# A change to a kernel

A Trainium2 kernel in raw Bass. Each change is traced through the code before it is run; then its result is given, and at the end why.

## The inputs

From the reference program:

~~~python
kernel_name = 'mk_decoder_preln_d1_seqx_r2_9893c3'
~~~

The reference program's inputs, by name, type and shape:

~~~text
x: float32 [8, 512, 512]
ctx_1024: float32 [8, 512, 512]
L0_attn_queries: float32 [4, 128, 512]
L0_attn_combiners: float32 [4, 512, 128]
L0_xattn_Wq: float32 [512, 512]
L0_xattn_bq: float32 [512]
L0_xattn_Wk: float32 [512, 512]
L0_xattn_bk: float32 [512]
L0_xattn_Wv: float32 [512, 512]
L0_xattn_bv: float32 [512]
L0_ffn_router_w: float32 [512, 16]
L0_ffn_router_b: float32 [16]
L0_ffn_w_gate: float32 [16, 512, 704]
L0_ffn_w_up: float32 [16, 512, 704]
L0_ffn_w_down: float32 [16, 704, 512]
L0_ffn_sw_gate: float32 [512, 704]
L0_ffn_sw_up: float32 [512, 704]
L0_ffn_sw_down: float32 [704, 512]
~~~

## The kernel

This version passes the check below. Parts that the changes do not touch are left out, as marked.

~~~python
from contextlib import ExitStack
import concourse.bass as bass
from concourse import mybir
F32 = mybir.dt.float32
F32R = mybir.dt.float32r
BF16 = mybir.dt.bfloat16
I32 = mybir.dt.int32
U32 = mybir.dt.uint32
ALU = mybir.AluOpType
ACT = mybir.ActivationFunctionType
AX_X = mybir.AxisListType.X
P = 128
B, S, D = 8, 512, 512
NT = S // P
NC = D // P
H = NC
N = B * S
E, K, F = 16, 2, 704
CAP = -(-5 * N * K // (4 * E))
ET = CAP // P
NSLOT = E * ET
FC = -(-F // P)
FH = F - (FC - 1) * P
GU = 2 * (FC - 1) + 1
WC = GU + FC
PAD = CAP
EPS = 1e-5
SCALE = float(D) ** -0.5
BANKS = 8
ROWS = 98
XS = 3
def three_pass(pe, out, parts):
    last = None
    todo = []
    for lh, ll, rh, rl in parts:
        todo += [(lh, rh), (lh, rl), (ll, rh)]
    for i, (left, right) in enumerate(todo):
        last = pe.matmul(out, left, right, start=(i == 0), stop=(i == len(todo) - 1))
    return last
def build(nc, a):
    Y = nc.dram_tensor("tokens_normed", (N + PAD, D), F32, kind="Internal").ap()
    YT = nc.dram_tensor("tokens_normed_T", (2, B, D, S), F32, kind="Internal").ap()
    slots = nc.dram_tensor("slots", (E * CAP, 2), F32, kind="Internal").ap()
    with ExitStack() as ctx:
        def sb(name, shape, dt):
            return ctx.enter_context(nc.sbuf_tensor(name, shape, dt))
        base, _ = nc.bump_sbuf(ROWS * D * 4)
        placed = []
        def at(row, shape, dt=F32):
            placed.append(row)
            return nc.alloc_sbuf_tensor_at(f"buffer{len(placed)}", [P] + shape, dt, offset=base + int(row * D * 4))
        shared = {
            "ident": sb("ident", [P, P], F32),
# ... lines 54 to 56 left out
            "ps": [ctx.enter_context(nc.psum_tensor(f"ps{i}", [P, 512], F32)) for i in range(BANKS)],
        }
        attn = phase1(nc, ctx, a, Y, YT, shared, at)
        phase2(nc, ctx, a, Y, YT, shared, at, attn)
def phase1(nc, ctx, a, Y, YT, shared, at):
    out = a["out"]
    ident, slot_list, slots = shared["ident"], shared["slot_list"], shared["slots"]
    ps = shared["ps"]
    def sb(name, shape, dt):
        return ctx.enter_context(nc.sbuf_tensor(name, shape, dt))
    def sem(name):
        return ctx.enter_context(nc.semaphore(name))
    BANK = {"Y1T": (0, 1, 2, 3), "V": (4, 5, 6, 7), "Y2T": (0, 1, 2, 3), "LP": (0,), "LX": (0,), "Q": (4, 5, 6, 7),
            "G": (1,), "YT": (2, 3, 4, 5), "T": (6, 7, 0, 1), "SC": (2, 3, 4, 5), "X": (6,), "M": (7,),
            "PT": (0, 1, 2, 3), "A": (5, 6, 7, 0), "PV": (1, 2, 3, 4),
            "W": (5, 6, 7, 0), "KR": (4,), "QB": (2,)}
    LAST_BANK = {"Y2T": (5, 6, 7, 4), "LP": (4,), "LX": (4,), "X": (5,)}
    def bank_of(step, b, i=0):
        return ps[(LAST_BANK if b == B - 1 and step in LAST_BANK else BANK)[step][i]]
    s_mm = {k: ctx.enter_context(nc.semaphore(f"s_mm_{k}")) for k in BANK}
    s_ev = {k: ctx.enter_context(nc.semaphore(f"s_ev_{k}")) for k in BANK}
    def filled(eng, step, b, i=0):
        eng.wait_ge(s_mm[step], len(BANK[step]) * b + i + 1)
    def drained(eng, step, b, i=0):
        if 0 <= b < B:
            eng.wait_ge(s_ev[step], len(BANK[step]) * b + i + 1)
    WH, WL = at(22, [NC, D], F32R), at(26, [NC, D], F32R)
    VWH, VWL = at(30, [NC, D], F32R), at(34, [NC, D], F32R)
    QT = at(0, [H, H, P])
    CT = at(4, [H, H * P])
    key_row, bv_all = at(50, [D]), at(51, [D])
    rw = sb("rw", [P, NC, E], F32)
    rwp = sb("rwp", [P, NC, P], F32R)
    logits_T = sb("logits_T", [P, S], F32)
    rb_all = sb("rb_all", [P, E], F32)
    bias_col = sb("bias_col", [P, 2 * NC], F32)
    qbias = sb("qbias", [P, 2 * NC + 1], F32)
    before = sb("before", [P, P], BF16)
    ones = sb("ones", [P, P], BF16)
    iota_e = sb("iota_e", [P, E], F32)
    pairs = sb("pairs", [P, B, K, NT, 2], F32)
    slot_u = sb("slot_u", [P, B, K, NT], U32)
    magic, flip = sb("magic", [P, NT], I32), sb("flip", [P, NT], I32)
# ... lines 100 to 103 left out
    G = at(12, [H * P])
    M = at(13, [H * P])
    y1h, y1l = at(68, [NC, S], F32R), at(72, [NC, S], F32R)
    qh, ql = at(52, [NC, S], F32R), at(56, [NC, S], F32R)
    wk_raw = at(52, [NC, D])
    wq_raw, wv_raw = at(88, [NC, D]), at(84, [NC, D])
    krow_products = at(56, [NT, D])
    craw = at(14, [NC, S])
    ch, cl = at(60, [NC, S], F32R), at(64, [NC, S], F32R)
    vh, vl = at(76, [NT, D], F32R), at(80, [NT, D], F32R)
    prob = at(88, [NT, S])
    y2h = at(88, [NC, S], F32R)
    y2l_rows = [at(8, [NC, S], F32R)] * (B - 2) + [at(38, [NC, S], F32R), at(52, [NC, S], F32R)]
    def y2l(b):
        return y2l_rows[b]
    ph, pl = y1h, y1l
    y2 = at(84, [NT, D])
    stats = sb("stats", [P, NT, 6], F32)
    mv = sb("mv", [P, NT, 2], F32)
    veps, rt = sb("veps", [P, NT], F32), sb("rt", [P, NT], F32)
    rstd = [sb(f"rstd{k}", [P, NT], F32) for k in range(3)]
    shift = [sb(f"shift{k}", [P, NT], F32) for k in range(3)]
# ... lines 126 to 144 left out
    s_ch, s_cl = sem("s_ch"), sem("s_cl")
    s_vh = sem("s_vh")
    s_qh, s_nb, s_ph = sem("s_qh"), sem("s_nb"), sem("s_ph")
    s_y2, s_base, s_xb = sem("s_y2"), sem("s_base"), sem("s_xb")
    s_stat = [sem(f"s_stat{k}") for k in range(3)]
    s_krow = sem("s_krow")
    s_lg, s_le, s_pick = sem("s_lg"), sem("s_le"), sem("s_pick")
    s_pair, s_empty, s_scat = sem("s_pair"), sem("s_empty"), sem("s_scat")
    s_fill = sem("s_fill")
    s_out, s_yout, s_ytout = sem("s_out"), sem("s_yout"), sem("s_ytout")
    s_zero, s_pad = sem("s_zero"), sem("s_pad")
    s_y2h, s_rwz, s_rw = sem("s_y2h"), sem("s_rwz"), sem("s_rw")
    s_dve = sem("s_dve")
    s_cnt = sem("s_cnt")
    def sync(sp):
        def load_x(b):
            if b >= XS:
                sp.wait_ge(s_out, 16 * (b - XS + 1))
            sp.dma_start(x[b % XS][:], a["x"][b].rearrange("(t p) d -> p t d", p=P)).then_inc(s_x[b % XS], 16)
        for dst, src in ((bias_col[:, 0:NC], a["bq"].rearrange("(c p) -> p c", p=P)),
                         (bias_col[:, NC:2 * NC], a["bk"].rearrange("(c p) -> p c", p=P)),
                         (bv_all[:], a["bv"].partition_broadcast(P)),
                         (rb_all[:], a["rb"].partition_broadcast(P)),
                         (rw[:], a["rw"].rearrange("(c p) e -> p c e", p=P))):
            with nc.allow_non_contiguous_dma(reason="a few columns of biases"):
                sp.dma_start(dst, src).then_inc(s_small, 16)
        for j in range(NC):
            rows = slice(j * P, (j + 1) * P)
            sp.dma_start(wq_raw[:, j, :], a["WqT"][rows, :]).then_inc(s_wqk[j], 16)
            sp.dma_start(wk_raw[:, j, :], a["WkT"][rows, :]).then_inc(s_wqk[j], 16)
            if j == NC - 2:
                load_x(0)
        sp.dma_start(wv_raw[:], a["Wv"].rearrange("(c p) n -> p c n", p=P)).then_inc(s_wv, 16)
        sp.dma_start(CT[:], a["CT"]).then_inc(s_w, 16)
        sp.dma_start(QT[:], a["QT"]).then_inc(s_w, 16)
        def step(name, b):
            if name == "C":
                if b >= 1:
                    sp.wait_ge(s_cl, NC * b)
                sp.dma_start(craw[:], a["ctxT"][b].rearrange("(c p) k -> p c k", p=P)).then_inc(s_c, 16)
                if b == 0:
                    for first in range(1, XS):
                        load_x(first)
            if name == "Y2T":
                sp.wait_ge(s_y2h, NC * (b + 1))
                sp.dma_start(YT[0, b].rearrange("(c p) s -> p c s", p=P), y2h[:].bitcast(F32)).then_inc(s_ytout, 16)
                drained(sp, "Y2T", b, NC - 1)
                sp.dma_start(YT[1, b].rearrange("(c p) s -> p c s", p=P), y2l(b)[:].bitcast(F32)).then_inc(s_ytout, 16)
            if name == "PV":
                rows = slice(b * S, (b + 1) * S)
                sp.wait_ge(s_y2, NT * (b + 1))
                sp.wait_ge(s_yout, 16 * b)
                sp.dma_start(Y[rows, :].rearrange("(t p) d -> p t d", p=P), y2[:]).then_inc(s_yout, 16)
                sp.wait_ge(s_base, NT * (b + 1))
                sp.wait_ge(s_out, 16 * b)
                sp.dma_start(out[rows, :].rearrange("(t p) d -> p t d", p=P), x[b % XS][:]).then_inc(s_out, 16)
                if b + XS < B:
                    load_x(b + XS)
        return step
    def gpsimd(pool):
        n_pool = [0]
        def link(ins):
            n_pool[0] += 1
            ins.then_inc(s_pool, 1)
            pool.wait_ge(s_pool, n_pool[0])
        link(pool.memset(ident[:], 0.0))
        pool.affine_select(out=ident[:], in_=ident[:], compare_op=ALU.not_equal, fill=1.0, base=0,
                           pattern=[[-1, P]], channel_multiplier=1).then_inc(s_const, 1)
        link(pool.memset(before[:], 1.0))
        pool.affine_select(out=before[:], in_=before[:], compare_op=ALU.is_gt, fill=0.0, base=0,
                           pattern=[[1, P]], channel_multiplier=-1).then_inc(s_const, 1)
        pool.memset(ones[:], 1.0).then_inc(s_const, 1)
        pool.memset(rwp[:].bitcast(F32), 0.0).then_inc(s_rwz, 1)
        pool.memset(count[:], 0.0).then_inc(s_const, 1)
        pool.memset(flip[:], -1)
        pool.memset(eps_col[:], EPS)
        pool.memset(magic[:], 0x5F3759E0).then_inc(s_const, 1)
        pool.iota(iota_e[:], [[1, E]], 0, 0, True).then_inc(s_const, 1)
        for k in range(K):
            pool.iota(pairs[:, :, k, :, 0].bitcast(I32), [[S, B], [P, NT]], 0, 1).then_inc(s_const, 1)
        pool.memset(vh[:, 0, :].bitcast(F32), 0.0).then_inc(s_zero, 1)
        pool.wait_ge(s_zero, 1)
        for dst in (Y, out):
            pool.dma_start(dst[N:N + PAD, :].rearrange("(t p) d -> p t d", p=P),
                           vh[:, 0, :].bitcast(F32).unsqueeze(1).to_broadcast([P, PAD // P, D])).then_inc(s_pad, 16)
        pool.wait_ge(s_pad, 32)
        pool.memset(slot_list[:, :, 1], 0.0).then_inc(s_empty, 1)
# ... lines 232 to 235 left out
        def step(name, b):
            if name == "C":
                if b >= 1:
                    filled(pool, "SC", b - 1, NT - 1)
                for c in range(NC):
                    pool.wait_ge(s_ch, NC * b + c + 1)
                    pool.tensor_tensor(cl[:, c, :], craw[:, c, :], ch[:, c, :].bitcast(F32),
                                       ALU.subtract).then_inc(s_cl, 1)
            if name == "PV":
                for t in range(NT):
# ... lines 246 to 263 left out
    def scalar(act):
        def copy(dst, src):
            return act.activation(dst, src, ACT.Copy)
        def normalise(k, dst, b, done):
            act.wait_ge(s_stat[k], b + 1)
            for t in range(NT):
                act.activation(dst[:, t, :], x[b % XS][:, t, :], ACT.Identity, bias=shift[k][:, t:t + 1],
                               scale=rstd[k][:, t:t + 1]).then_inc(done, 1)
        def normalise_x2(b):
            if b >= 1:
                act.wait_ge(s_yout, 16 * b)
                act.wait_ge(s_base, NT * b)
                filled(act, "Y2T", b - 1, NC - 1)
            normalise(2, y2, b, s_y2)
        def step(name, b):
            if name == "LN0":
                if b >= 1:
                    filled(act, "Y1T", b - 1, NC - 1)
                    act.wait_ge(s_krow, b)
                normalise(0, y, b, s_y0)
            if name == "T":
                for q in range(H):
                    filled(act, "T", b, q)
                    bank = bank_of("T", b, q)
                    copy(y[:, q, :], bank[:]).then_inc(s_ev["T"], 1)
            if name == "M":
                filled(act, "M", b)
                bank = bank_of("M", b, 0)
                copy(M[:], bank[:]).then_inc(s_ev["M"], 1)
            if name == "LN1":
                filled(act, "M", b)
                normalise(1, y, b, s_y1)
            if name == "LN2" and b == B - 1:
                normalise_x2(b)
            if name == "WV":
                act.wait_ge(s_small, 16 * 5)
                act.wait_ge(s_rwz, 1)
                copy(rwp[:, :, 0:E], rw[:]).then_inc(s_rw, 1)
                act.wait_ge(s_wv, 16)
                for c in range(NC):
                    copy(VWH[:, c, :], wv_raw[:, c, :]).then_inc(s_wh, 1)
            if name == "INIT":
                for c in range(NC):
                    filled(act, "W", 0, c)
                    bank = bank_of("W", b, c)
                    copy(WH[:, c, :], bank[:]).then_inc(s_whi, 1)
            if name == "Y1T":
                for c in range(NC):
                    filled(act, "Y1T", b, c)
                    bank = bank_of("Y1T", b, c)
                    copy(y1h[:, c, :], bank[:]).then_inc(s_y1h, 1)
            if name == "Y2T":
                for c in range(NC):
                    filled(act, "Y2T", b, c)
                    bank = bank_of("Y2T", b, c)
                    copy(y2h[:, c, :], bank[:]).then_inc(s_y2h, 1)
            if name == "LP":
                filled(act, "LP", b)
                bank = bank_of("LP", b)
                copy(logits_T[:], bank[:]).then_inc(s_ev["LP"], 1)
            if name == "L1":
                act.wait_ge(s_lg, b + 1)
                for t in range(NT):
                    act.activation(lg[:, t, :], lg[:, t, :], ACT.Exp, bias=lmax[:, t:t + 1],
                                   accum_out=lsum[:, t:t + 1]).then_inc(s_le, 1)
            if name == "Q":
                for c in range(NC):
                    filled(act, "Q", b, c)
                    bank = bank_of("Q", b, c)
                    act.activation(qh[:, c, :], bank[:], ACT.Identity, bias=qbias[:, 2 * c:2 * c + 1])\
                       .then_inc(s_qh, 1)
            if name == "G":
                if b >= 2:
                    act.wait_ge(s_ytout, 32 * (b - 1))
                filled(act, "G", b)
                bank = bank_of("G", b, 0)
                copy(G[:], bank[:]).then_inc(s_ev["G"], 1)
                for c in range(NC):
                    filled(act, "YT", b, c)
                    bank = bank_of("YT", b, c)
                    copy(yT[:, c, :], bank[:]).then_inc(s_ev["YT"], 1)
            if name == "SC":
                if b >= 1:
                    act.wait_ge(s_ytout, 32 * b)
                for t in range(NT):
                    act.wait_ge(s_nb, NT * b + t + 1)
                    filled(act, "SC", b, t)
                    bank = bank_of("SC", b, t)
                    act.activation(prob[:, t, :], bank[:], ACT.Exp, bias=nbias[:, t:t + 1],
                                         scale=SCALE, accum_out=rsum[:, t:t + 1]).then_inc(s_ev["SC"], 1)
            if name == "PT":
                for c in range(NT):
                    filled(act, "PT", b, c)
                    bank = bank_of("PT", b, c)
                    copy(ph[:, c, :], bank[:]).then_inc(s_ph, 1)
            if name == "C":
                act.wait_ge(s_c, 16 * (b + 1))
                if b >= 1:
                    filled(act, "SC", b - 1, NT - 1)
                for c in range(NC):
                    copy(ch[:, c, :], craw[:, c, :]).then_inc(s_ch, 1)
            if name == "V":
                for t in range(NT):
                    filled(act, "V", b, t)
                    bank = bank_of("V", b, t)
                    copy(vh[:, t, :], bank[:]).then_inc(s_vh, 1)
                    if t == 1 and b >= 1:
                        normalise_x2(b - 1)
        return step
    def vector(dve):
        n_dve = [0]
        def link(ins):
            n_dve[0] += 1
            ins.then_inc(s_dve, 1)
            dve.wait_ge(s_dve, n_dve[0])
        def inverse_deviation(k):
            link(dve.tensor_tensor(veps[:], mv[:, :, 1], eps_col[:].to_broadcast([P, NT]), ALU.add))
            link(dve.scalar_tensor_tensor(rstd[k][:].bitcast(I32), veps[:].bitcast(I32), 1, flip[:],
                                          ALU.logical_shift_right, ALU.bitwise_xor))
            link(dve.tensor_tensor(rstd[k][:].bitcast(I32), rstd[k][:].bitcast(I32), magic[:], ALU.add))
            for _ in range(3):
                link(dve.tensor_tensor(rt[:], rstd[k][:], rstd[k][:], ALU.mult))
                link(dve.scalar_tensor_tensor(rt[:], rt[:], -0.5, veps[:], ALU.mult, ALU.mult))
                link(dve.scalar_tensor_tensor(rstd[k][:], rt[:], 1.5, rstd[k][:], ALU.add, ALU.mult))
        def statistics(b, t):
            return dve.bn_stats(stats[:, t, :], x[b % XS][:, t, :])
        def deviations(k, b, used, counted=False):
            if not counted:
                for t in range(NT):
                    last = statistics(b, t)
                link(last)
            for t in range(NT):
                last = dve.bn_aggr(mv[:, t, :], stats[:, t, :])
            link(last)
            dve.wait_ge(used, NT * b)
            inverse_deviation(k)
            dve.scalar_tensor_tensor(shift[k][:], mv[:, :, 0], -1.0, rstd[k][:], ALU.mult, ALU.mult)\
                .then_inc(s_stat[k], 1)
# ... lines 402 to 406 left out
        def step(name, b):
            if name == "INIT":
                for c in range(NC):
# ... lines 410 to 412 left out
                    dve.tensor_tensor(WL[:, c, :], bank[:], WH[:, c, :].bitcast(F32), ALU.subtract)\
                        .then_inc(s_ev["W"], 1)
                filled(dve, "KR", 0)
                bank = bank_of("KR", b, 0)
                dve.tensor_copy(key_row[:], bank[:]).then_inc(s_ev["KR"], 1)
            if name == "WV":
                for c in range(NC):
                    dve.wait_ge(s_wh, c + 1)
                    last = dve.tensor_tensor(VWL[:, c, :], wv_raw[:, c, :], VWH[:, c, :].bitcast(F32), ALU.subtract)
                last.then_inc(s_wh, 1)
                dve.wait_ge(s_rw, 1)
                dve.tensor_tensor(rwp[:, :, E:2 * E], rw[:], rwp[:, :, 0:E].bitcast(F32), ALU.subtract).then_inc(s_rw, 1)
            if name == "Y2T":
                for c in range(NC):
                    dve.wait_ge(s_y2h, NC * b + c + 1)
                    filled(dve, "Y2T", b, c)
                    bank = bank_of("Y2T", b, c)
                    dve.tensor_tensor(y2l(b)[:, c, :], bank[:], y2h[:, c, :].bitcast(F32), ALU.subtract)\
                        .then_inc(s_ev["Y2T"], 1)
            if name == "QB":
                filled(dve, "QB", 0)
                bank = bank_of("QB", b, 0)
                dve.tensor_copy(qbias[:], bank[:, 0:2 * NC + 1]).then_inc(s_ev["QB"], 1)
                drained(dve, "QB", 0)
            if name == "ST0":
# ... lines 438 to 440 left out
            if name == "A":
                for t in range(NT):
                    filled(dve, "A", b, t)
                    bank = bank_of("A", b, t)
                    dve.tensor_tensor(x[b % XS][:, t, :], bank[:], x[b % XS][:, t, :], ALU.add).then_inc(s_ev["A"], 1)
            if name == "LN1":
                drained(dve, "A", b, NT - 1)
                deviations(1, b, s_y1)
            if name == "V":
                dve.wait_ge(s_y1, NT * (b + 1))
                if b >= 1:
                    filled(dve, "PT", b - 1, NT - 1)
                for t in range(NT):
                    last = dve.tensor_tensor_reduce(krow_products[:, t, :], y[:, t, :], key_row[:], 1.0, 0.0,
                                                    ALU.mult, ALU.add, krow[:, t:t + 1])
                    if b + 1 < B:
                        if t == 0:
                            dve.wait_ge(s_x[(b + 1) % XS], 16 * ((b + 1) // XS + 1))
                        last = statistics(b + 1, t)
                    if t == NT - 1:
                        link(last)
                    dve.wait_ge(s_vh, NT * b + t + 1)
                    bank = bank_of("V", b, t)
                    dve.tensor_tensor(vl[:, t, :], bank[:], vh[:, t, :].bitcast(F32), ALU.subtract)\
                        .then_inc(s_ev["V"], 1)
                dve.tensor_tensor(krow[:], krow[:], qbias[:, 2 * NC:2 * NC + 1].to_broadcast([P, NT]), ALU.add)\
                    .then_inc(s_krow, 1)
            if name == "Y1T":
                for c in range(NC):
                    dve.wait_ge(s_y1h, NC * b + c + 1)
                    filled(dve, "Y1T", b, c)
                    bank = bank_of("Y1T", b, c)
                    dve.tensor_tensor(y1l[:, c, :], bank[:], y1h[:, c, :].bitcast(F32), ALU.subtract)\
                        .then_inc(s_ev["Y1T"], 1)
            if name == "Q":
                for c in range(NC):
# ... lines 477 to 479 left out
                    dve.scalar_tensor_tensor(ql[:, c, :], bank[:], qbias[:, 2 * c:2 * c + 1],
                                               qh[:, c, :].bitcast(F32), ALU.add, ALU.subtract)\
                        .then_inc(s_ev["Q"], 1)
            if name == "SC":
                dve.wait_ge(s_krow, b + 1)
                for t in range(NT):
                    filled(dve, "SC", b, t)
# ... lines 487 to 489 left out
                    dve.tensor_scalar(nbias[:, t:t + 1], mr[:, t:t + 1], krow[:, t:t + 1], -SCALE,
                                      ALU.subtract, ALU.mult).then_inc(s_nb, 1)
            if name == "PT":
                for c in range(NT):
# ... lines 494 to 496 left out
                    dve.tensor_tensor(pl[:, c, :], bank[:], ph[:, c, :].bitcast(F32), ALU.subtract)\
                        .then_inc(s_ev["PT"], 1)
            if name == "PV":
                drained(dve, "SC", b, NT - 1)
                link(dve.reciprocal(rinv[:], rsum[:]))
                for t in range(NT):
                    filled(dve, "PV", b, t)
                    dve.wait_ge(s_xb, NT * b + t + 1)
                    bank = bank_of("PV", b, t)
                    dve.scalar_tensor_tensor(x[b % XS][:, t, :], bank[:], rinv[:, t:t + 1],
                                                   x[b % XS][:, t, :], ALU.mult, ALU.add).then_inc(s_ev["PV"], 1)
            if name == "LN2":
                drained(dve, "PV", b, NT - 1)
                deviations(2, b, s_y2)
            if name == "L1":
                filled(dve, "LX", b)
                bank = bank_of("LX", b)[:].rearrange("p (t m) -> p t m", m=P)
                link(dve.tensor_tensor(lg[:], bank[:, :, 0:E], rb_all[:].unsqueeze(1).to_broadcast([P, NT, E]), ALU.add))
                dve.tensor_tensor(lg[:], bank[:, :, E:2 * E], lg[:], ALU.add).then_inc(s_ev["LX"], 1)
                drained(dve, "LX", b)
                dve.tensor_reduce(lmax[:], lg[:], AX_X, ALU.max, negate=True).then_inc(s_lg, 1)
            if name == "L2":
                dve.wait_ge(s_le, NT * (b + 1))
                link(dve.reciprocal(linv[:], lsum[:]))
                link(dve.tensor_tensor(lg[:], lg[:], linv[:].unsqueeze(2).to_broadcast([P, NT, E]), ALU.mult))
                for t in range(NT):
# ... lines 523 to 539 left out
            if name == "X":
                filled(dve, "X", b)
                bank = bank_of("X", b, 0)
                for k in range(K):
                    last = dve.tensor_tensor(pos2[:, k], bank[:, 0:NT * E].rearrange("p (t e) -> p t e", e=E),
                                             oh[:, k], ALU.mult)
                last.then_inc(s_ev["X"], 1)
                drained(dve, "X", b)
                link(dve.tensor_reduce(pos[:], pos2[:], AX_X, ALU.add))
# ... lines 549 to 562 left out
    def tensor(pe):
        def f32_group(out, pairs):
            for i, (left, right) in enumerate(pairs):
                last = pe.matmul(out, left, right, start=(i == 0), stop=(i == len(pairs) - 1))
            return last
        def transposes(step, b, src, c):
            for t in range(NT):
                last = pe.transpose(bank_of(step, b, c)[:, t * P:(t + 1) * P], src[:, t, c * P:(c + 1) * P],
                                    ident[:])
            last.then_inc(s_mm[step], 1)
        pe.wait_ge(s_const, 8)
        def step(name, b):
            if name == "INIT":
                for j in range(NC):
                    pe.wait_ge(s_wqk[j], 32)
                    for c in range(NC):
                        last = pe.matmul(bank_of("W", b, c)[:], wq_raw[:, j, c * P:(c + 1) * P], wk_raw[:, j, :],
                                         start=(j == 0), stop=(j == NC - 1))
                        if j == NC - 1:
                            last.then_inc(s_mm["W"], 1)
                pe.wait_ge(s_bkb, 1)
                pe.wait_ge(s_small, 16 * 5)
                f32_group(bank_of("KR", b)[:], [(M[:, j * P:(j + 1) * P], wq_raw[:, j, :])
                                                for j in range(NC)]).then_inc(s_mm["KR"], 1)
            if name == "QB":
                drained(pe, "YT", 0, 0)
# ... lines 589 to 592 left out
                f32_group(bank[:, 2 * NC:2 * NC + 1], [(M[:, j * P:(j + 1) * P], bias_col[:, j:j + 1])
                                                       for j in range(NC)]).then_inc(s_mm["QB"], 1)
            if name == "V":
                if b == 0:
# ... lines 597 to 600 left out
                for t in range(NT):
                    cols = slice(t * P, (t + 1) * P)
                    parts = [(ch[:, c, cols], cl[:, c, cols], VWH[:, c, :], VWL[:, c, :]) for c in range(NC)]
                    three_pass(pe, bank_of("V", b, t)[:], parts).then_inc(s_mm["V"], 1)
            if name == "Y1T":
                pe.wait_ge(s_y1, NT * (b + 1))
# ... lines 607 to 617 left out
            if name == "Q":
                drained(pe, "Y1T", b, NC - 1)
                if b == 0:
                    drained(pe, "W", 0, NC - 1)
                for c in range(NC):
                    drained(pe, "V", b, c)
                    cols = slice(c * P, (c + 1) * P)
                    parts = [(WH[:, j, cols], WL[:, j, cols], y1h[:, j, :], y1l[:, j, :]) for j in range(NC)]
                    three_pass(pe, bank_of("Q", b, c)[:], parts).then_inc(s_mm["Q"], 1)
            if name == "LP":
                drained(pe, "Y2T", b, NC - 1)
                pe.wait_ge(s_rw, 2)
                products = [(rwp[:, c, :], y[:, c, :]) for c in range(NC) for y in (y2h, y2l(b))]
                f32_group(bank_of("LP", b)[:], products).then_inc(s_mm["LP"], 1)
            if name == "LX":
                drained(pe, "LP", b)
                for t in range(NT):
                    cols = slice(t * P, (t + 1) * P)
                    last = pe.transpose(bank_of("LX", b)[:, cols], logits_T[:, cols], ident[:])
                last.then_inc(s_mm["LX"], 1)
            if name == "G":
                pe.wait_ge(s_y0, NT * (b + 1))
                drained(pe, "Y2T", b - 2, 3)
                for q in range(H):
                    cols = slice(q * P, (q + 1) * P)
                    last = f32_group(bank_of("G", b)[:, cols], [(y[:, t, cols], y[:, t, cols]) for t in range(NT)])
                last.then_inc(s_mm["G"], 1)
                drained(pe, "Q", b - 1, 1)
                if b == 0:
                    drained(pe, "KR", 0)
                    drained(pe, "W", 0, NC - 1)
                for c in range(NC):
                    transposes("YT", b, y, c)
            if name == "T":
                if b == 0:
                    pe.wait_ge(s_w, 32)
                drained(pe, "Q", b - 1, 3)
                drained(pe, "G", b)
                for q in range(H):
                    if q == 2:
                        drained(pe, "LX", b - 2)
                    pe.matmul(bank_of("T", b, q)[:], G[:, q * P:(q + 1) * P], CT[:, q, :],
                              start=True, stop=True).then_inc(s_mm["T"], 1)
            if name == "SC":
                drained(pe, "Q", b, NC - 1)
                drained(pe, "YT", b + 1, 3)
                for t in range(NT):
                    cols = slice(t * P, (t + 1) * P)
                    three_pass(pe, bank_of("SC", b, t)[:], [(qh[:, c, cols], ql[:, c, cols], ch[:, c, :], cl[:, c, :])
                                                            for c in range(NC)]).then_inc(s_mm["SC"], 1)
            if name == "X":
                pe.wait_ge(s_pick, b + 1)
                drained(pe, "T", b + 2, 0)
                pe.wait_ge(s_cnt, b)
                for t in range(NT):
                    pairs = [(before[:], picked[:, t, :])] + [(ones[:], picked[:, i, :]) for i in range(t)]
                    last = f32_group(bank_of("X", b)[:, t * E:(t + 1) * E], pairs + [(ones[:], count[:])])
                last.then_inc(s_mm["X"], 1)
            if name == "M":
                drained(pe, "T", b, H - 1)
                for h in range(H):
                    cols = slice(h * P, (h + 1) * P)
                    last = f32_group(bank_of("M", b)[:, cols], [(QT[:, h, q, :], y[:, q, cols]) for q in range(H)])
                last.then_inc(s_mm["M"], 1)
            if name == "PT":
                drained(pe, "SC", b, NT - 1)
# ... lines 684 to 686 left out
            if name == "A":
# ... lines 688 to 691 left out
                for t in range(NT):
                    if t == NT - 1:
                        drained(pe, "PT", b - 1, 0)
                    for h in range(H):
                        cols = slice(h * P, (h + 1) * P)
                        last = pe.matmul(bank_of("A", b, t)[:, cols], yT[:, h, t * P:(t + 1) * P], M[:, cols],
                                         start=True, stop=True)
                    last.then_inc(s_mm["A"], 1)
            if name == "PV":
                drained(pe, "PT", b, NT - 1)
                for t in range(NT):
                    cols = slice(t * P, (t + 1) * P)
                    three_pass(pe, bank_of("PV", b, t)[:], [(ph[:, c, cols], pl[:, c, cols], vh[:, c, :], vl[:, c, :])
                                                            for c in range(NT)]).then_inc(s_mm["PV"], 1)
        return step
    return {"sync": sync, "gpsimd": gpsimd, "scalar": scalar, "vector": vector, "tensor": tensor,
            "filled": filled, "drained": drained, "s_cl": s_cl, "s_krow": s_krow, "s_xb": s_xb, "s_base": s_base,
            "s_yout": s_yout, "s_ytout": s_ytout, "s_out": s_out, "s_scat": s_scat}
def phase2(nc, ctx, a, Y, YT, shared, at, attn):
    out = a["out"]
    ident, slot_list, slot_index, slots = (shared[k] for k in ("ident", "slot_list", "slot_index", "slots"))
    filled, drained = attn["filled"], attn["drained"]
    RING = 22
    RAW = 6
    TMP = 3
    def sem(name):
        return ctx.enter_context(nc.semaphore(name))
    ps = shared["ps"]
# ... lines 720 to 743 left out
    NG = len(groups)
# ... lines 745 to 747 left out
    def cuts(g):
        n = tiles_of[g] * P
        return [(0, n)] if n <= 512 else [(0, n // 2), (n // 2, n // 2)]
    units = [(g, c, j) for g in range(NG) for c in range(FC) for j in range(len(cuts(g)))]
    unit_no = {u: n for n, u in enumerate(units)}
    n_chunks = (1 + E) * WC
    FIRST = RING - RAW
    ahead = {"V": [("WEIGHTS", (0, 2))], "Q": [("WEIGHTS", (2, 6)), ("WEIGHTS", (6, 8))], "SC": [("LOAD", 0)],
             "PT": [("WEIGHTS", (8, FIRST))]}
    order = []
    for i in range(-1, B):
        steps = [("Y1T", i), ("V", i), ("ST0", i + 1), ("Y2T", i - 1), ("LN0", i + 1), ("INIT", i + 1),
                 ("Q", i), ("LP", i - 1), ("G", i + 1), ("LX", i - 1), ("T", i + 1), ("L1", i - 1), ("L2", i - 1),
                 ("WV", i + 1), ("QB", i + 1), ("SC", i), ("X", i - 1), ("M", i + 1), ("PT", i),
                 ("C", i + 1), ("A", i + 1), ("LN1", i + 1), ("SCATTER", i - 1), ("PV", i), ("LN2", i)]
        if i == -1:
            steps.remove(("C", 0))
            steps.insert(steps.index(("WV", 0)), ("C", 0))
            steps.append(("V", 0))
        if i == 0:
            steps.remove(("V", 0))
        for name, b in steps:
            if 0 <= b < (1 if name in ("INIT", "WV", "QB") else B):
                order.append((name, b))
            if i == B - 1:
                order += ahead.get(name, [])
            if (name, b) == ("A", B - 1):
                order.append(("RAW", 0))
    router = {(0, 2): [("Y2T", B - 1)], (0, 3): [("LP", B - 1)], (0, 4): [("LX", B - 1), ("L1", B - 1)],
              (1, 0): [("L2", B - 1)], (1, 1): [("X", B - 1)]}
    def ring_slot_free(eng, n):
        if n < 4:
            filled(eng, "A", B - 1, NT - 1)
        elif n < 6:
            eng.wait_ge(attn["s_cl"], NC * B)
        elif n < 8:
            eng.wait_ge(attn["s_out"], 16 * (B - 2))
        elif n < 16:
            filled(eng, "Q", B - 1, NC - 1)
        elif n < 18:
            filled(eng, "LP", B - 2)
            eng.wait_ge(attn["s_ytout"], 32 * (B - 1))
        elif n >= 20:
            eng.wait_ge(attn["s_out"], 16 * (B - 1))
    def split_after(g, step):
        job, _, _, last = groups[g]
        if g == 0 and step == 0:
            return list(range(FIRST, WC))
        if g == 1 and step == 3:
            return list(range(WC, RING))
        if not last:
            return []
        done = range(GU, WC) if step == "down" else range(2 * step, min(2 * step + 2, GU))
        return [job * WC + i + RING for i in done if job * WC + i + RING < n_chunks]
    def wait_last_use(eng, n):
        job, i = divmod(n, WC)
        g = B - 1 + job
        if i < GU:
            eng.wait_ge(s_gu, unit_no[(g, i // 2, len(cuts(g)) - 1)] + 1)
        else:
            eng.wait_ge(s_down, tiles_before[g + 1])
    def adds_of(g, t):
        return sum(tiles > t for tiles in tiles_of[:g])
    def rows_of(c):
        return P if c < FC - 1 else FH
    def tail(g):
        after = tiles_of[g + 1] if g + 1 < NG and groups[g + 1][0] > 0 else 0
        for t in range(max(tiles_of[g], after)):
            if t < after:
                yield "x", g + 1, t
            if t < tiles_of[g]:
                yield "down", g, t
    def sync(sp):
        step = attn["sync"](sp)
        def load_tokens(g):
            if g >= 2:
                sp.wait_ge(s_gu, unit_no[(g - 2, FC - 1, 0)] + 1)
            sp.wait_ge(attn["s_ytout"], 32 * (g + 1))
            for part, dst in enumerate((yh[g % 2], yl[g % 2])):
                sp.dma_start(dst[:].bitcast(F32), YT[part, g].rearrange("(c p) s -> p c s", p=P)).then_inc(s_xn[g % 2], 16)
        def load_weights(n):
            if n >= RAW:
                sp.wait_ge(s_wl, n - RAW + 1)
            elif n == 0:
                filled(sp, "M", B - 1)
            job, i = divmod(n, WC)
            sp.dma_start(wraw[n % RAW][:], a["wts"][job, :, i * D:(i + 1) * D]).then_inc(s_raw[n % RAW], 16)
        for name, b in order:
            if name == "RAW":
                for n in range(RAW):
                    load_weights(n)
            elif name == "WEIGHTS":
                for n in range(*b):
                    load_weights(n + RAW)
            elif name == "LOAD":
                filled(sp, "SC", B - 1, NT - 1)
                load_tokens(0)
            else:
                step(name, b)
        sp.wait_ge(attn["s_base"], NT * B)
        sp.wait_ge(attn["s_yout"], 16 * B)
        step("Y2T", B - 1)
        filled(sp, "LP", B - 1)
        sp.wait_ge(attn["s_ytout"], 32 * B)
        for g in range(1, B):
            load_tokens(g)
            if g == 3:
                sp.wait_ge(attn["s_scat"], 16 * K * NT * B)
                sp.dma_start(slot_list[:].rearrange("p (e t) k -> p e (t k)", e=E),
                             slots.rearrange("(e p t) k -> p e (t k)", e=E, t=ET)).then_inc(s_list, 16)
        for n in range(RING, n_chunks):
            load_weights(n)
        sp.wait_ge(attn["s_out"], 16 * B)
    def gpsimd(pool):
        step = attn["gpsimd"](pool)
        def split(n):
            pool.wait_ge(s_wh, n + 1)
            pool.tensor_tensor(wl[n % RING][:], wraw[n % RAW][:], wh[n % RING][:].bitcast(F32),
                               ALU.subtract).then_inc(s_wl, 1)
        def rows_at(e, t):
            return bass.IndirectOffsetOnAxis(ap=slot_index[:, e * ET + t:e * ET + t + 1], axis=0)
        def gather(g):
            if g <= B + 1:
                pool.wait_ge(s_gu, unit_no[(B - 2, FC - 1, 0)] + 1)
            else:
                pool.wait_ge(s_xT, gathered[g - 1])
            for t in range(ET):
                pool.indirect_dma_start(xn[g % 2][:, t, :], None, Y[:, :], rows_at(groups[g][1], t),
                                        bounds_check=N + PAD - 1).then_inc(s_xg[g % 2], 16)
# ... lines 877 to 882 left out
        for g, (job, part, tiles, last) in enumerate(groups):
            if g + 1 < NG and groups[g + 1][0] > 0:
                if g + 1 == B:
                    pool.wait_ge(attn["s_yout"], 16 * B)
                    pool.wait_ge(s_index, 1)
                gather(g + 1)
# ... lines 889 to 893 left out
            for t in range(tiles):
                pool.wait_ge(s_ost, tiles_before[g] + t + 1)
                if job == 0:
                    pool.wait_ge(attn["s_out"], 16 * (part + 1))
                    pool.dma_start(out[part * S + t * P:part * S + (t + 1) * P, :], ost[:, t, :],
                                   accum_op=ALU.add).then_inc(s_add[t], 16)
# ... lines 900 to 909 left out
    def scalar(act):
        step = attn["scalar"](act)
        def copy(dst, src):
            return act.activation(dst, src, ACT.Copy)
        def split(n):
            act.wait_ge(s_raw[n % RAW], 16 * (n // RAW + 1))
            if n >= RING:
                wait_last_use(act, n - RING)
            else:
                ring_slot_free(act, n)
            copy(wh[n % RING][:], wraw[n % RAW][:]).then_inc(s_wh, 1)
        def x_hi(g, t):
            cols = slice(t * P, (t + 1) * P)
            n = gathered[g] + t
            act.wait_ge(s_xT, n + 1)
            copy(xh[:, :, cols], x_bank[n % 2][:].rearrange("p (c n) -> p c n", c=NC)).then_inc(s_xh, 1)
        def h_hi(u):
            g, c, j = units[u]
            first, n = cuts(g)[j]
            act.wait_ge(s_ht, u + 1)
            copy(hh[0:rows_of(c), c, first:first + n], ht[u % TMP][0:rows_of(c), 0:n]).then_inc(s_hh, 1)
        for name, b in order:
            if name == "WEIGHTS":
                for n in range(*b):
                    split(n)
            elif name not in ("RAW", "LOAD"):
                step(name, b)
        act.wait_ge(attn["s_xb"], NT * B)
        for g in range(NG):
            for c in range(FC):
# ... lines 940 to 962 left out
    def vector(dve):
        step = attn["vector"](dve)
        def x_lo(g, t):
            n = gathered[g] + t
            dve.wait_ge(s_xh, n + 1)
            cols = slice(t * P, (t + 1) * P)
            src = x_bank[n % 2][:].rearrange("p (c n) -> p c n", c=NC)
            dve.tensor_tensor(xl[:, :, cols], src, xh[:, :, cols].bitcast(F32), ALU.subtract).then_inc(s_xl, 1)
        def h_lo(u):
            g, c, j = units[u]
            first, n = cuts(g)[j]
            rows = rows_of(c)
            lo = hl[:, c] if c < FC - 1 else hh[FH:P, c]
            dve.wait_ge(s_hh, u + 1)
            dve.tensor_tensor(lo[:, first:first + n], ht[u % TMP][0:rows, 0:n],
                              hh[0:rows, c, first:first + n].bitcast(F32), ALU.subtract).then_inc(s_hl, 1)
        for name, b in order:
            if name not in ("RAW", "LOAD", "WEIGHTS"):
                step(name, b)
        for g, (job, part, _, _) in enumerate(groups):
# ... lines 983 to 999 left out
            for what, gx, t in tail(g):
# ... lines 1001 to 1005 left out
                if n == 0:
                    dve.wait_ge(attn["s_out"], 16 * B)
                    dve.wait_ge(attn["s_ytout"], 32 * B)
                if adds_of(g, t):
                    dve.wait_ge(s_add[t], 16 * adds_of(g, t))
# ... lines 1011 to 1016 left out
        step = attn["tensor"](pe)
        def transpose_tile(g, t):
            n = gathered[g] + t
            pe.wait_ge(s_xg[g % 2], 16 * ET * ((g - B) // 2 + 1))
            if n >= 2:
                pe.wait_ge(s_xl, n - 1)
            for c in range(NC):
                ins = pe.transpose(x_bank[n % 2][:, c * P:(c + 1) * P], xn[g % 2][:, t, c * P:(c + 1) * P],
                                   ident[:])
            ins.then_inc(s_xT, 1)
# ... lines 1027 to 1088 left out
def kernel(x, ctx_1024, L0_attn_queries, L0_attn_combiners, L0_xattn_Wq, L0_xattn_bq, L0_xattn_Wk, L0_xattn_bk,
# ... lines 1090 to 1094 left out
    def chunks(gate, up, down):
        j = gate.shape[0]
        full = (FC - 1) * P
        g = gate.reshape(j, NC, P, F)
        u = up.reshape(j, NC, P, F)
        pairs = np.stack([g[..., :full].reshape(j, NC, P, FC - 1, P), u[..., :full].reshape(j, NC, P, FC - 1, P)], 4)
        pairs = pairs.transpose(0, 2, 3, 4, 1, 5).reshape(j, P, (GU - 1) * D)
        mixed = np.concatenate([g[..., full:], u[..., full:]], 3).transpose(0, 2, 1, 3).reshape(j, P, D)
        d = np.concatenate([down, down[:, F - FH:]], 1).reshape(j, FC, P, D).transpose(0, 2, 1, 3)
        return np.concatenate([pairs, mixed, d.reshape(j, P, FC * D)], 2)
# ... lines 1105 to 1121 left out
    args = {k: nc.dram_tensor(f"in_{k}", v.shape, F32, kind="ExternalInput").ap() for k, v in arrays.items()}
    args["out"] = nc.dram_tensor("out_tokens", (N + PAD, D), F32, kind="ExternalOutput").ap()
# ... lines 1124 to 1127 left out
~~~

## The check

Each version is built for the chip and then run in the instruction-level simulator with its race detector on. The run must end, and the outputs must be finite and agree with the reference within bounds. A version can fail by a data race, a semaphore race, a deadlock, NaN or inf, wrong values, a read of memory that it has not written, or a refusal by the build. The simulator fills memory that was never written with NaN and refuses most reads of bytes that still belong to an earlier tile.

## Change 1, to the kernel above

~~~diff
--- before.py
+++ after.py
@@ -66,12 +66,15 @@
         return ctx.enter_context(nc.sbuf_tensor(name, shape, dt))
     def sem(name):
         return ctx.enter_context(nc.semaphore(name))
-    BANK = {"Y1T": (0, 1, 2, 3), "V": (4, 5, 6, 7), "Y2T": (0, 1, 2, 3), "LP": (0,), "LX": (0,), "Q": (4, 5, 6, 7),
-            "G": (1,), "YT": (2, 3, 4, 5), "T": (6, 7, 0, 1), "SC": (2, 3, 4, 5), "X": (6,), "M": (7,),
+    BANK = {"Y1T": (0, 1, 2, 3), "V": (4, 5, 6, 7), "Y2T": (0, 1, 2, 3), "LP": (0,), "LX": (2,), "Q": (4, 5, 6, 7),
+            "G": (1,), "YT": (2, 3, 4, 5), "T": (6, 7, 0, 1), "SC": (3, 4, 5, 2), "X": (6,), "M": (7,),
             "PT": (0, 1, 2, 3), "A": (5, 6, 7, 0), "PV": (1, 2, 3, 4),
             "W": (5, 6, 7, 0), "KR": (4,), "QB": (2,)}
     LAST_BANK = {"Y2T": (5, 6, 7, 4), "LP": (4,), "LX": (4,), "X": (5,)}
+    LX_BESIDE_SCORES = 6
     def bank_of(step, b, i=0):
+        if (step, b) == ("LX", B - 2):
+            return ps[LX_BESIDE_SCORES]
         return ps[(LAST_BANK if b == B - 1 and step in LAST_BANK else BANK)[step][i]]
     s_mm = {k: ctx.enter_context(nc.semaphore(f"s_mm_{k}")) for k in BANK}
     s_ev = {k: ctx.enter_context(nc.semaphore(f"s_ev_{k}")) for k in BANK}
@@ -86,8 +89,8 @@
     CT = at(4, [H, H * P])
     key_row, bv_all = at(50, [D]), at(51, [D])
     rw = sb("rw", [P, NC, E], F32)
-    rwp = sb("rwp", [P, NC, P], F32R)
-    logits_T = sb("logits_T", [P, S], F32)
+    rwp = sb("rwp", [P, NC, 2 * E], F32R)
+    logits_T = sb("logits_T", [2 * E, S], F32)
     rb_all = sb("rb_all", [P, E], F32)
     bias_col = sb("bias_col", [P, 2 * NC], F32)
     qbias = sb("qbias", [P, 2 * NC + 1], F32)
@@ -153,7 +156,7 @@
     s_fill = sem("s_fill")
     s_out, s_yout, s_ytout = sem("s_out"), sem("s_yout"), sem("s_ytout")
     s_zero, s_pad = sem("s_zero"), sem("s_pad")
-    s_y2h, s_rwz, s_rw = sem("s_y2h"), sem("s_rwz"), sem("s_rw")
+    s_y2h, s_rw = sem("s_y2h"), sem("s_rw")
     s_dve = sem("s_dve")
     s_cnt = sem("s_cnt")
     def sync(sp):
@@ -214,7 +217,6 @@
         pool.affine_select(out=before[:], in_=before[:], compare_op=ALU.is_gt, fill=0.0, base=0,
                            pattern=[[1, P]], channel_multiplier=-1).then_inc(s_const, 1)
         pool.memset(ones[:], 1.0).then_inc(s_const, 1)
-        pool.memset(rwp[:].bitcast(F32), 0.0).then_inc(s_rwz, 1)
         pool.memset(count[:], 0.0).then_inc(s_const, 1)
         pool.memset(flip[:], -1)
         pool.memset(eps_col[:], EPS)
@@ -297,7 +299,6 @@
                 normalise_x2(b)
             if name == "WV":
                 act.wait_ge(s_small, 16 * 5)
-                act.wait_ge(s_rwz, 1)
                 copy(rwp[:, :, 0:E], rw[:]).then_inc(s_rw, 1)
                 act.wait_ge(s_wv, 16)
                 for c in range(NC):
@@ -320,7 +321,7 @@
             if name == "LP":
                 filled(act, "LP", b)
                 bank = bank_of("LP", b)
-                copy(logits_T[:], bank[:]).then_inc(s_ev["LP"], 1)
+                copy(logits_T[:], bank[0:2 * E, :]).then_inc(s_ev["LP"], 1)
             if name == "L1":
                 act.wait_ge(s_lg, b + 1)
                 for t in range(NT):
@@ -450,6 +451,14 @@
                 dve.wait_ge(s_y1, NT * (b + 1))
                 if b >= 1:
                     filled(dve, "PT", b - 1, NT - 1)
+                def residual(t):
+                    dve.wait_ge(s_vh, NT * b + t + 1)
+                    bank = bank_of("V", b, t)
+                    dve.tensor_tensor(vl[:, t, :], bank[:], vh[:, t, :].bitcast(F32), ALU.subtract)\
+                        .then_inc(s_ev["V"], 1)
+                if b == 0:
+                    for t in range(NT):
+                        residual(t)
                 for t in range(NT):
                     last = dve.tensor_tensor_reduce(krow_products[:, t, :], y[:, t, :], key_row[:], 1.0, 0.0,
                                                     ALU.mult, ALU.add, krow[:, t:t + 1])
@@ -459,10 +468,8 @@
                         last = statistics(b + 1, t)
                     if t == NT - 1:
                         link(last)
-                    dve.wait_ge(s_vh, NT * b + t + 1)
-                    bank = bank_of("V", b, t)
-                    dve.tensor_tensor(vl[:, t, :], bank[:], vh[:, t, :].bitcast(F32), ALU.subtract)\
-                        .then_inc(s_ev["V"], 1)
+                    if b >= 1:
+                        residual(t)
                 dve.tensor_tensor(krow[:], krow[:], qbias[:, 2 * NC:2 * NC + 1].to_broadcast([P, NT]), ALU.add)\
                     .then_inc(s_krow, 1)
             if name == "Y1T":
@@ -510,7 +517,7 @@
                 deviations(2, b, s_y2)
             if name == "L1":
                 filled(dve, "LX", b)
-                bank = bank_of("LX", b)[:].rearrange("p (t m) -> p t m", m=P)
+                bank = bank_of("LX", b)[:, 0:NT * 2 * E].rearrange("p (t m) -> p t m", m=2 * E)
                 link(dve.tensor_tensor(lg[:], bank[:, :, 0:E], rb_all[:].unsqueeze(1).to_broadcast([P, NT, E]), ALU.add))
                 dve.tensor_tensor(lg[:], bank[:, :, E:2 * E], lg[:], ALU.add).then_inc(s_ev["LX"], 1)
                 drained(dve, "LX", b)
@@ -628,12 +635,12 @@
                 drained(pe, "Y2T", b, NC - 1)
                 pe.wait_ge(s_rw, 2)
                 products = [(rwp[:, c, :], y[:, c, :]) for c in range(NC) for y in (y2h, y2l(b))]
-                f32_group(bank_of("LP", b)[:], products).then_inc(s_mm["LP"], 1)
+                f32_group(bank_of("LP", b)[0:2 * E, :], products).then_inc(s_mm["LP"], 1)
             if name == "LX":
                 drained(pe, "LP", b)
                 for t in range(NT):
-                    cols = slice(t * P, (t + 1) * P)
-                    last = pe.transpose(bank_of("LX", b)[:, cols], logits_T[:, cols], ident[:])
+                    last = pe.transpose(bank_of("LX", b)[:, t * 2 * E:(t + 1) * 2 * E], logits_T[:, t * P:(t + 1) * P],
+                                        ident[0:2 * E, 0:2 * E])
                 last.then_inc(s_mm["LX"], 1)
             if name == "G":
                 pe.wait_ge(s_y0, NT * (b + 1))
@@ -655,13 +662,15 @@
                 drained(pe, "G", b)
                 for q in range(H):
                     if q == 2:
-                        drained(pe, "LX", b - 2)
+                        drained(pe, "LP", b - 2)
                     pe.matmul(bank_of("T", b, q)[:], G[:, q * P:(q + 1) * P], CT[:, q, :],
                               start=True, stop=True).then_inc(s_mm["T"], 1)
             if name == "SC":
                 drained(pe, "Q", b, NC - 1)
                 drained(pe, "YT", b + 1, 3)
                 for t in range(NT):
+                    if t == NT - 1 and b < B - 1:
+                        drained(pe, "LX", b - 1)
                     cols = slice(t * P, (t + 1) * P)
                     three_pass(pe, bank_of("SC", b, t)[:], [(qh[:, c, cols], ql[:, c, cols], ch[:, c, :], cl[:, c, :])
                                                             for c in range(NC)]).then_inc(s_mm["SC"], 1)
@@ -757,9 +766,12 @@
     order = []
     for i in range(-1, B):
         steps = [("Y1T", i), ("V", i), ("ST0", i + 1), ("Y2T", i - 1), ("LN0", i + 1), ("INIT", i + 1),
-                 ("Q", i), ("LP", i - 1), ("G", i + 1), ("LX", i - 1), ("T", i + 1), ("L1", i - 1), ("L2", i - 1),
+                 ("Q", i), ("G", i + 1), ("LP", i - 1), ("T", i + 1), ("LX", i - 1), ("L1", i - 1), ("L2", i - 1),
                  ("WV", i + 1), ("QB", i + 1), ("SC", i), ("X", i - 1), ("M", i + 1), ("PT", i),
                  ("C", i + 1), ("A", i + 1), ("LN1", i + 1), ("SCATTER", i - 1), ("PV", i), ("LN2", i)]
+        if i == B - 1:
+            steps = [("Y1T", i), ("V", i), ("Y2T", i - 1), ("Q", i), ("LP", i - 1), ("SC", i), ("LX", i - 1),
+                     ("L1", i - 1), ("PT", i), ("L2", i - 1), ("PV", i), ("X", i - 1), ("SCATTER", i - 1), ("LN2", i)]
         if i == -1:
             steps.remove(("C", 0))
             steps.insert(steps.index(("WV", 0)), ("C", 0))
~~~

### Trace

1. The diff, hunk by hunk.
- `BANK`: LX moves from bank 0 to 2; SC from (2,3,4,5) to (3,4,5,2). `bank_of` gives LX(6) bank 6. LX(7) stays in bank 4.
- `rwp` becomes [P, NC, 32] and `logits_T` [32, 512]; `s_rwz`, its memset and its wait go.
- ScalarE LP copies `bank[0:32]`; PE LP writes `[0:32]`; LX transposes 32 rows into 4 x 32 columns; DVE L1 reads 128 columns.
- DVE V: `residual(t)`, all before the row products for b = 0, interleaved for b >= 1.
- PE T: at q = 2 it waits for LP(b-2) instead of LX(b-2). PE SC: at t = 3 it waits for LX(b-1) if b < 7.
- `order`: G(i+1) moves before LP(i-1), and LX(i-1) goes after T(i+1). A separate list serves i = 7.

2. Narrow `rwp`. Is any column left unwritten? ScalarE writes 0:16 and DVE writes 16:32, each incrementing `s_rw`; PE has `pe.wait_ge(s_rw, 2)`. DVE reads 0:16 after `dve.wait_ge(s_rw, 1)`. All 32 columns are written, so the memset is not needed. `s_const` loses nothing, since the memset incremented `s_rwz`; `pe.wait_ge(s_const, 8)` still counts 2+1+1+1+1+2 = 8.

3. Shapes. LP: a stationary operand with 32 columns gives 32 output partitions, 512 columns, one bank. LX: input [32,128], identity [32,32], output [128,32], four of them in 128 columns. L1's rearranged view with m = 32 matches, and all starts are at partition 0. Legal.

4. DVE V(0). `residual` waits for `s_vh` 1..4, raised by ScalarE V(0), which for b = 0 needs only PE V(0). `vl` is at rows 80-83 and `krow_products` at 56-59: disjoint. `link(last)` still precedes the `krow` addition. Closed, with no cycle.

5. Bank 2 in a middle trip, i = 3. PE order: Q(3), G(4) with YT(4), LP(2), T(4), LX(2), SC(3). Can LX(2) overwrite YT(4,0) in bank 2 before ScalarE reads it? LX has `drained(pe, "LP", b)`. ScalarE now runs step G(4), with its four yT copies, before step LP(2). ScalarE is strict FIFO, so s_ev["LP"] = 3 follows those copies. Closed. SC(3) at t = 3 waits for LX(2), which closes bank 2 again. Its t = 0 in bank 3 is covered by `drained(pe, "YT", b + 1, 3)`.

6. Bank 0: T(4) at q = 2 waits for s_ev["LP"] >= 3, which is LP(2). LP now precedes T on both engines. Closed without a cycle.

7. Last trip, i = 7. LX(6) uses bank 6, last held by Q(7,2); SC(7) before it waited for Q(7,3). X(6) waits for `s_pick`, which DVE produces after L1(6). SC(7) in bank 2 follows LX(5), whose drain SC(6) awaited. ScalarE runs SC(7), L1(6), PT(7); DVE runs SC(7), L1(6), PT(7); PE runs SC(7), LX(6), PT(7). No printed wait points backwards. GpSimd's PV and SCATTER bodies are partly left out, and nothing is concluded about them.

8. G before LP on PE: which SBUF buffers depended on the old order? LP(i-1) reads `y2h` and `y2l(i-1)`. `y2h` shares rows 88-91 with `prob`, written by ScalarE SC(i) after `filled(act, "SC", b, t)`. LP(i-1) still precedes SC(i) on PE, where matmuls complete in program order. Closed for `y2h`.

9. `y2l(b)` for b < 6 is `at(8, [NC, S], F32R)`, rows 8-11. Who else uses them? The declaration of `yT` is left out, so its row must come from printed lines. ScalarE step G has `if b >= 2: act.wait_ge(s_ytout, 32 * (b - 1))` before writing `G` and `yT`. `s_ytout` counts only DMAs out of `y2h` and `y2l`. `G` is row 12 and `y2h` rows 88-91, so this wait guards `yT` against the DMA still reading `y2l`.

10. A second witness: `ring_slot_free` lets slots n < 4 go after `filled(eng, "A", B - 1, NT - 1)`. Taking two rows per slot in ascending order, the printed guards fit: slots 4-5 need `s_cl` (`craw`, 14-17), slots 8-15 need Q(7) (`WH` to `VWL`, 22-37), slots 16-17 need LP(6) and `s_ytout` (`y2l(6)`, 38-41). Slots 0-3 are then rows 6-13, and A(7) reads `yT` and `M` (row 13). Both witnesses put `yT` on rows 8-11, shared with `y2l(0..5)`.

11. Now the order, i = 1. PE Y2T(0) fills banks; DVE writes `y2l(0)` to rows 8-11; SP sends it out, and `s_ytout` reaches 32. In the old order PE did LP(0), then G(2) and YT(2). ScalarE's `filled(act, "YT", b, c)` therefore implied that LP(0) had finished reading `y2l(0)`.

12. In the new order PE does G(2), YT(2), then LP(0). ScalarE G(2) waits for `s_ytout` >= 32, `filled` G and `filled` YT c, then runs `copy(yT[:, c, :], bank[:])`. None of these covers LP(0). In the other direction LP(0) waits for `drained(pe, "Y2T", b, NC - 1)` and `s_rw` >= 2, neither raised by the yT copies. PE's reads of rows 8-11 and ScalarE's writes to them are unordered. The same pair meets at each i = 1..6: yT(i+1) against y2l(i-1). i = 0 has no LP, and i = 7 has no G.

13. Could an indirect wait close it? ScalarE's own LP step comes after its G step in `order`, and `drained(pe, "G", b)` appears only later, in PE T. DVE does not stand between them. Nothing closes it. Values could be wrong too: if ScalarE wins, the low part used by the logits is a tile of transposed tokens.

14. Weighing. Bank moves, the narrow router product and the last trip close on printed waits. The reordering removes the implied order between LP's read of `y2l` and the write of `yT` on the inferred shared rows. With the race detector on, this is met at i = 1, before any comparison of outputs. The forecast is a data race; the residual doubt is the left-out declaration of `yT`.

Verdict before the run: it fails with a data race (chance of passing: 8 in 100).

### Result

The version failed with a data race.

~~~text
RaceCondition: Single-core race (core 0)
WRITE(buffer13_61) without proper synchronization with prior op READ(buffer31_79) which is PE instruction #562, but this WRITE is only synchronized with PE instructions through #548.
Prior Instruction I-10334 :  PE Matmult out=[dt.float32@ps0_set:[[512, 32], [1, 512]]] in=[dt.float32r@buffer31_79_set:[[2048, 128], [1, 512]], dt.float32r@rwp_set:[[128, 128], [1, 32]]] start_tensor_calc=False stop_tensor_calc=False tile_size=(128, 32) tile_position=(0, 0) 
Current Instruction I-2836 : ACT Activation wait:S[s_mm_YT]>=9 out=[dt.float32@buffer13_61_set:[[2048, 128], [1, 512]]] in=[dt.float32@ps2_set:[[512, 128], [1, 512]], 0, 1, 0] func=ActivationFunctionType.Copy  update:S[s_ev_YT]++1
~~~

## Trying a fix

Step 12 found it: `s_mm_YT>=9` is YT(2), c = 0, copied by ScalarE from `ps2`; PE #562 is LP(0) reading `y2l(0)` through `rwp`, likely on `yT`'s rows. ScalarE must await LP(b-2) before its first yT copy, leaving the new PE order intact.

~~~diff
--- before.py
+++ after.py
@@ -340,4 +340,6 @@
                 bank = bank_of("G", b, 0)
                 copy(G[:], bank[:]).then_inc(s_ev["G"], 1)
+                if b >= 2:
+                    filled(act, "LP", b - 2)
                 for c in range(NC):
                     filled(act, "YT", b, c)
~~~

For b = 2..7 the wait asks for `s_mm["LP"]` >= b - 1, raised by the last matmul of LP(b-2), so every `y2l` read precedes the copies. PE issues G(b), YT(b) and LP(b-2) without waiting for ScalarE's G step, so no cycle follows. ScalarE's later LP step awaits the same count. The remaining risk is a second fault in left-out GpSimd bodies, whose last-trip order also changed. Chance of passing: 82 in 100.

The patched version passed the check.

The run confirms that the wait is enough for the simulator and its race detector; the patched version was not run on a chip. The patch cures the fault: the yT copies of G(b) now follow LP(b-2). G, YT and the G copy still go ahead of LP; given up is the overlap of the yT copies with LP. The "likely" about `yT`'s rows rested on a left-out declaration. The GpSimd risk did not show.

## Why change 1 failed

The deciding rule, that a write to shared rows must be ordered after the earlier reads of them, comes from the code and the message. Before the change PE did LP ahead of YT, and matmuls finish in program order, so `filled(act, "YT", b, c)` implied that the read was over. A chip could meet the fault: the Trainium skill (Trainium Architecture — The Big Picture) says that engines run in parallel and synchronise only through semaphores, and LP could multiply transposed tokens as low parts (not run).

The trace in hindsight. The forecast was right, and step 12 decided it. Steps 9 and 10 inferred that `yT` lies on rows 8-11, since its declaration is left out; the message, pairing the YT write with the `y2l` read, settles that the two overlap. The recounts hold: `s_const` is 8, the clash spans i = 1..6, and `y2l(0..5)` share rows 8-11. Step 7 left the omitted GpSimd bodies open; the pass of the patched version reports no fault there.

To carry over. When a step moves ahead of another on the producing engine, list the buffers that the displaced step reads and check whether another engine's later write to those bytes, through the same or an overlaid buffer, relied on the old order through a semaphore of the moved step.
